# A change to a kernel

A Trainium2 kernel in raw Bass. Each change is traced through the code before it is run; then its result is given, and at the end why.

## The inputs

From the reference program:

~~~python
kernel_name = 'mk_xattn_ffn_d1_seqx_r2_9a7529'
~~~

The reference program's inputs, by name, type and shape:

~~~text
x: float32 [4, 1024, 512]
ctx_1024: float32 [4, 1024, 512]
L0_ffn_weight: float32 [512, 512]
~~~

## The kernel

This version passes the check below.

~~~python
from contextlib import ExitStack
import concourse.bass as bass
from concourse import mybir
ALU = mybir.AluOpType
ACT = mybir.ActivationFunctionType
AX_X = mybir.AxisListType.X
F32 = mybir.dt.float32
F32R = mybir.dt.float32r
BF16 = mybir.dt.bfloat16
P = 128
B, L, D = 4, 1024, 512
NT = L // P
NC = D // P
HD = D // 2
HALF = L // 2
HT = NT // 2
EPS = 1e-5
QPOS, QNEG = 7.0, -8.0
QMIN = 1e-5
ROUND = 1.5 * 2.0**23
CONSTS = 3 * 16
ITEMS = ([(j, P * j, HALF) for j in range(HT - 1)] + [(HT - 1, HALF - P, HALF + P)]
         + [(j, HALF, L) for j in range(HT - 1)] + [(HT - 1, HALF + P, L)] + [(j, P * j, L) for j in range(HT, NT)])
NI = len(ITEMS)
SLOTS = NT + 2
FRONT_A = [[(0, 5), (0, 6)], [(0, 7)], [(0, 9)], [(0, 10)], [(0, 11)], [], [], [],
           [(1, 0)], [(1, 2), (1, 3)]]
FRONT_B = [[], [(0, 8)], [], [], [], [], [], [],
           [(1, 1)], [(1, 4)]]
EARLY = 5
UNITS = [[], [], [0], [1], [2], [3, 4], [5, 6], [7], [], []]
POOL_UNITS = (4, 5)
NU = 2 * NC
AHEAD = 2
CUTS = (5, 3)
STATS_AHEAD = 4
def item_base(k):
    return sum(end - first for _, first, end in ITEMS[:k])
def item_of_tile(j, i):
    return next(k for k, (key, first, end) in enumerate(ITEMS) if key == j and first <= P * i < end)
def has_diagonal(k):
    return ITEMS[k][1] == P * ITEMS[k][0]
def diagonals_before(b, k):
    return NT * b + sum(has_diagonal(i) for i in range(k))
def build(nc, x_in, ctx_in, w_in, ident_in, had_in, mask_in, out):
    with ExitStack() as stack:
        def sb(name, shape, dt=F32):
            return stack.enter_context(nc.sbuf_tensor(name, shape, dt))
        def sem(name):
            return stack.enter_context(nc.semaphore(name))
        def bank(name):
            return stack.enter_context(nc.psum_tensor(name, [P, D], F32))
        ps_item = [bank(f"ps_item{i}") for i in range(2)]
        ps_att = [bank(f"ps_att{i}") for i in range(2)]
        ps_ut = bank("ps_ut")
        ps_had = bank("ps_had")
        ps_qt = stack.enter_context(nc.psum_tensor("ps_qt", [P, 2 * D], BF16))
        ps_ffn = bank("ps_ffn")
        ident = sb("ident", [P, P])
        ident_b = sb("ident_b", [P, P], BF16)
        had = sb("had", [P, P])
        had_r = sb("had_r", [P, 2, 2 * P], F32R)
        mask = sb("mask", [P, P])
        mean_scales = sb("mean_scales", [P, 2])
        minus_half = sb("minus_half", [P, 1])
        round_up = sb("round_up", [P, 1])
        eps = sb("eps", [P, 2])
        ones = sb("ones", [P, P])
        w_raw = sb("w_raw", [P, NC, D])
        w_abs = sb("w_abs", [P, NC])
        w_scale = sb("w_scale", [P, NC])
        w_thr = sb("w_thr", [P, NC])
        w_nthr = sb("w_nthr", [P, NC])
        w_below = sb("w_below", [P, NC, D], BF16)
        w_tern = sb("w_tern", [P, NC, D], BF16)
        w_diag = sb("w_diag", [P, NC, P])
        w_t = sb("w_t", [P, NC, D], BF16)
        w_row = sb("w_row", [P, D])
        kt_raw = sb("kt_raw", [P, NC, L])
        kt_hi = sb("kt_hi", [P, NC, L], F32R)
        kt_lo = sb("kt_lo", [P, NC, L], F32R)
        x_raw = sb("x_raw", [P, NT, D])
        q_hi = sb("q_hi", [P, NT, D], F32R)
        q_lo = sb("q_lo", [P, NT, D], F32R)
        a_hi = sb("a_hi", [P, item_base(NI)], F32R)
        a_lo = sb("a_lo", [P, item_base(NI)], F32R)
        q_full = sb("q_full", [P, 2, D])
        z = sb("z", [P, 4, D])
        u = sb("u", [P, 2, D])
        ut_hi = sb("ut_hi", [P, D], F32R)
        ut_lo = sb("ut_lo", [P, D], F32R)
        junk = sb("junk", [P, D])
        v = sb("v", [P, D])
        q_int = sb("q_int", [P, D], BF16)
        qt = sb("qt", [P, NC, P], BF16)
        y = sb("y", [P, 4, D])
        bn = sb("bn", [P, NT, 6])
        mv = sb("mv", [P, NT, 2])
        var_eps = sb("var_eps", [P, NT])
        rstd = sb("rstd", [P, NT])
        z_sum = sb("z_sum", [P, NT])
        z_mean = sb("z_mean", [P, NT, 2])
        z_sq = sb("z_sq", [P, NT])
        z_sq_eps = sb("z_sq_eps", [P, NT])
        z_rstd = sb("z_rstd", [P, NT])
        h_max = sb("h_max", [P, NT])
        h_top = sb("h_top", [P, NT])
        h_inv = sb("h_inv", [P, NT])
        q_inv = sb("q_inv", [P, NT])
        q_scale = sb("q_scale", [P, NT])
        const_in = sem("const_in")
        weight_in = [sem(f"weight_in{k}") for k in range(NC)]
        kt_in = [sem(f"kt_in{n}") for n in range(NU)]
        x_in_sem = [sem(f"x_in{j}") for j in range(NT)]
        stored = [sem(f"stored{i}") for i in range(4)]
        item_done = sem("item_done")
        att_done = sem("att_done")
        ut_done = sem("ut_done")
        had_done = sem("had_done")
        qt_done = sem("qt_done")
        ffn_done = sem("ffn_done")
        wt_done = sem("wt_done")
        w_row_sum = sem("w_row_sum")
        kt_hi_done = sem("kt_hi_done")
        w_abs_done = sem("w_abs_done")
        w_diag_done = sem("w_diag_done")
        w_row_done = sem("w_row_done")
        wt_copied = sem("wt_copied")
        item_hi = sem("item_hi")
        q_hi_done = sem("q_hi_done")
        sq_done = sem("sq_done")
        ut_hi_done = sem("ut_hi_done")
        v_done = sem("v_done")
        had_r_done = sem("had_r_done")
        ones_done = sem("ones_done")
        ident_b_done = sem("ident_b_done")
        kt_lo_done = [sem(f"kt_lo_done{half}") for half in range(2)]
        masked = sem("masked")
        item_lo = sem("item_lo")
        bn_done = sem("bn_done")
        mv_done = sem("mv_done")
        q_done = sem("q_done")
        z_done = sem("z_done")
        z_mean_done = sem("z_mean_done")
        lower_done = sem("lower_done")
        ut_lo_done = sem("ut_lo_done")
        max_done = sem("max_done")
        top_done = sem("top_done")
        inv_done = sem("inv_done")
        q_inv_done = sem("q_inv_done")
        clipped = sem("clipped")
        qt_copied = sem("qt_copied")
        y_scaled = sem("y_scaled")
        w_scale_done = sem("w_scale_done")
        w_thr_done = sem("w_thr_done")
        w_below_done = sem("w_below_done")
        w_tern_done = sem("w_tern_done")
        pool_const = sem("pool_const")
        var_eps_done = sem("var_eps_done")
        rstd_done = sem("rstd_done")
        q_lo_done = sem("q_lo_done")
        x_sum_done = sem("x_sum_done")
        upper_done = sem("upper_done")
        z_eps_done = sem("z_eps_done")
        z_rstd_done = sem("z_rstd_done")
        y_done = sem("y_done")
        kt_chunks = ctx_in.rearrange("b (c p) t -> p (b c) t", p=P)
        w_rows = w_in.rearrange("(k p) i -> p k i", p=P)
        x_rows = x_in.rearrange("b (j p) d -> p (b j) d", p=P)
        out_rows = out.rearrange("b (j p) d -> p (b j) d", p=P)
        def f32(ap):
            return ap.bitcast(F32)
        def unit(n):
            half, c = divmod(n, NC)
            return c, slice(HALF * half, HALF * half + HALF)
        def item_parts(k):
            _, first, end = ITEMS[k]
            cols = slice(item_base(k), item_base(k + 1))
            return ps_item[k % 2][:, 0:end - first], a_hi[:, cols], a_lo[:, cols]
        wt_banks = [ps_qt[:], ps_had[:].bitcast(BF16)]
        block = stack.enter_context(nc.Block())
        @block.sync
        def _(sp):
            def load_kt(b, n):
                c, rows = unit(n)
                sp.dma_start(kt_raw[:, c:c + 1, rows], kt_chunks[:, bass.ds(NC * b + c, 1), rows]).then_inc(kt_in[n], 16)
            def load_x(b, j):
                sp.dma_start(x_raw[:, j:j + 1, :], x_rows[:, bass.ds(NT * b + j, 1), :]).then_inc(x_in_sem[j], 16)
            def batch(b, last):
                for s in range(SLOTS):
                    if not last and s < 2:
                        sp.wait_ge(kt_lo_done[s], NC * b + NC)
                        for n in range(NC * s, NC * s + NC):
                            load_kt(b + 1, n)
                    if not last and s < NT:
                        sp.wait_ge(z_done, NT * b + s + 1)
                        load_x(b + 1, s)
                    if s >= 3:
                        i = s - 3
                        sp.wait_ge(y_done, NT * b + i + 1)
                        sp.dma_start(out_rows[:, bass.ds(NT * b + i, 1), :], y[:, i % 4:i % 4 + 1, :]).then_inc(
                            stored[i % 4], 16)
                i = NT - 1
                sp.wait_ge(y_done, NT * b + i + 1)
                sp.dma_start(out_rows[:, bass.ds(NT * b + i, 1), :], y[:, i % 4:i % 4 + 1, :]).then_inc(
                    stored[i % 4], 16)
            for n in range(NC):
                load_kt(0, n)
            sp.dma_start(ident[:], ident_in).then_inc(const_in, 16)
            sp.dma_start(had[:], had_in).then_inc(const_in, 16)
            sp.dma_start(mask[:], mask_in).then_inc(const_in, 16)
            load_x(0, 0)
            for k in range(NC):
                sp.dma_start(w_raw[:, k:k + 1, :], w_rows[:, k:k + 1, :]).then_inc(weight_in[k], 16)
            for n in range(NC, NU):
                load_kt(0, n)
            load_x(0, 1)
            for j in range(2, NT):
                load_x(0, j)
            with sp.Fori(0, B - 1) as b:
                batch(b, False)
            batch(B - 1, True)
            for i in range(4):
                sp.wait_ge(stored[i], 16 * B * NT // 4)
        @block.tensor
        def _(pe):
            def item(b, k):
                j, first, end = ITEMS[k]
                ps = ps_item[k % 2]
                at_start = isinstance(b, int) and b == 0
                if not (at_start and k == 0):
                    pe.wait_ge(kt_lo_done[0], NC * b + NC)
                if end > HALF:
                    pe.wait_ge(kt_lo_done[1], NC * b + NC)
                if not (at_start and k < 2):
                    pe.wait_ge(item_lo, NI * b + k - 1)
                n = end - first
                steps = [(c, l, r) for l, r in ((kt_hi, kt_hi), (kt_hi, kt_lo), (kt_lo, kt_hi)) for c in range(NC)]
                for n_step, (c, l, r) in enumerate(steps):
                    if at_start and k == 0 and n_step < NC:
                        pe.wait_ge(kt_hi_done, c + 1)
                    elif at_start and k == 0 and n_step < 2 * NC:
                        pe.wait_ge(kt_lo_done[0], c + 1)
                    last = nc.tensor.matmul(ps[:, 0:n], l[:, c, P * j:P * j + P], r[:, c, first:end],
                                            start=(n_step == 0), stop=(n_step == len(steps) - 1))
                last.then_inc(item_done, 1)
            def attention(b, i, steps):
                if steps[0] == 0:
                    pe.wait_ge(item_lo, NI * b + max(item_of_tile(j, i) for j in range(i + 1)) + 1)
                    pe.wait_ge(q_lo_done, NT * b + i + 1)
                    pe.wait_ge(q_hi_done, NT * b + i + 1)
                for n in range(*steps):
                    j = n // 3
                    k = item_of_tile(j, i)
                    at = item_base(k) + P * i - ITEMS[k][1]
                    l, r = ((a_hi, q_hi), (a_hi, q_lo), (a_lo, q_hi))[n % 3]
                    last = nc.tensor.matmul(ps_att[i % 2][:], l[:, at:at + P], r[:, j, :],
                                            start=(n == 0), stop=(n == 3 * i + 2))
                if n == 3 * i + 2:
                    last.then_inc(att_done, 1)
            def transpose_u(b, i):
                pe.wait_ge(upper_done, NT * b + i + 1)
                pe.wait_ge(lower_done, NT * b + i + 1)
                for c in range(NC):
                    last = nc.tensor.transpose(ps_ut[:, P * c:P * c + P], u[:, i % 2, P * c:P * c + P], ident[:])
                last.then_inc(ut_done, 1)
            def hadamard(b, i):
                pe.wait_ge(ut_lo_done, NT * b + i + 1)
                for half in range(2):
                    out_cols = slice(2 * P * half, 2 * P * half + 2 * P)
                    for c in range(2):
                        cols = slice(P * (2 * half + c), P * (2 * half + c) + P)
                        nc.tensor.matmul(ps_had[:, out_cols], ut_hi[:, cols], had_r[:, c, :], start=(c == 0), stop=False)
                        last = nc.tensor.matmul(ps_had[:, out_cols], ut_lo[:, cols], had_r[:, c, :], start=False,
                                                stop=(c == 1))
                last.then_inc(had_done, 1)
            def transpose_q(b, i):
                pe.wait_ge(clipped, NT * b + i + 1)
                for c in range(NC):
                    last = nc.tensor.transpose(ps_qt[:, P * c:P * c + P], q_int[:, P * c:P * c + P], ident_b[:])
                last.then_inc(qt_done, 1)
            def ffn(b, i):
                pe.wait_ge(qt_copied, NT * b + i + 1)
                pe.wait_ge(y_scaled, NT * b + i)
                for c in range(NC):
                    last = nc.tensor.matmul(ps_ffn[:], qt[:, c, :], w_t[:, c, :], start=(c == 0), stop=(c == NC - 1))
                last.then_inc(ffn_done, 1)
            def front(b, items, last):
                for off, k in items:
                    if not (last and off):
                        item(b + off, k)
            def batch(b, last):
                for s in range(SLOTS):
                    total = 3 * (s + 1)
                    cuts = (total - sum(CUTS), total - CUTS[1], total) if 2 <= s < NT else (total, total, total)
                    if s == 0:
                        attention(b, s, (0, total))
                    front(b, FRONT_A[s], last)
                    if 0 < s < NT:
                        attention(b, s, (0, cuts[0]))
                    if 1 <= s <= NT:
                        transpose_u(b, s - 1)
                    if 2 <= s < NT:
                        attention(b, s, (cuts[0], cuts[1]))
                    if s >= 2:
                        transpose_q(b, s - 2)
                    if 2 <= s < NT:
                        attention(b, s, (cuts[1], cuts[2]))
                    front(b, FRONT_B[s], last)
                    if 1 <= s <= NT:
                        hadamard(b, s - 1)
                    if s >= 2:
                        ffn(b, s - 2)
            for k in range(4):
                item(0, k)
            for k in range(4, EARLY):
                item(0, k)
            pe.wait_ge(const_in, CONSTS)
            pe.wait_ge(ident_b_done, 1)
            pe.wait_ge(w_tern_done, NC)
            for c in range(NC):
                for k in range(NC):
                    last = nc.tensor.transpose(wt_banks[c // 2][:, D * (c % 2) + P * k:D * (c % 2) + P * k + P],
                                               w_tern[:, k, P * c:P * c + P], ident_b[:])
                if c % 2:
                    last.then_inc(wt_done, 1)
            pe.wait_ge(w_diag_done, NC)
            pe.wait_ge(ones_done, 1)
            for k in range(NC):
                last = nc.tensor.matmul(ps_ffn[:, P * k:P * k + P], ones[:], w_diag[:, k, :], start=True, stop=True)
            last.then_inc(w_row_sum, 1)
            pe.wait_ge(had_r_done, 4)
            with pe.Fori(0, B - 1) as b:
                batch(b, False)
            batch(B - 1, True)
        @block.scalar
        def _(act):
            def split_kt(b, n):
                c, rows = unit(n)
                if not (isinstance(b, int) and b == 0):
                    act.wait_ge(item_done, NI * (b - 1) + (NI if n >= NC else NI - HT))
                act.wait_ge(kt_in[n], 16 * b + 16)
                nc.scalar.copy(kt_hi[:, c, rows], kt_raw[:, c, rows]).then_inc(kt_hi_done, 1)
            def item(b, k):
                ps, hi, _ = item_parts(k)
                if has_diagonal(k):
                    act.wait_ge(masked, diagonals_before(b, k) + 1)
                else:
                    act.wait_ge(item_done, NI * b + k + 1)
                nc.scalar.copy(hi, ps).then_inc(item_hi, 1)
            def values_hi(b, i):
                act.wait_ge(q_done, NT * b + i + 1)
                nc.scalar.copy(q_hi[:, i, :], q_full[:, i % 2, :]).then_inc(q_hi_done, 1)
            def square(b, i):
                act.wait_ge(z_mean_done, NT * b + i + 1)
                nc.scalar.activation(junk[:], z[:, i % 4, :], ACT.Square, bias=z_mean[:, i, 0:1],
                                     accum_out=z_sq[:, i:i + 1]).then_inc(sq_done, 1)
            def split_u(b, i):
                act.wait_ge(ut_done, NT * b + i + 1)
                nc.scalar.copy(ut_hi[:], ps_ut[:]).then_inc(ut_hi_done, 1)
            def quantise(b, i):
                act.wait_ge(q_inv_done, NT * b + i + 1)
                nc.scalar.activation(v[:], ps_had[:], ACT.Identity, bias=round_up[:],
                                     scale=q_inv[:, i:i + 1]).then_inc(v_done, 1)
            def front(b, items, last):
                for off, k in items:
                    if not (last and off):
                        item(b + off, k)
            def batch(b, last):
                for s in range(SLOTS):
                    if 1 <= s <= NT:
                        square(b, s - 1)
                    if s >= 2:
                        quantise(b, s - 2)
                    front(b, FRONT_A[s], last)
                    if 1 <= s <= NT:
                        split_u(b, s - 1)
                    if not last:
                        for n in UNITS[s]:
                            split_kt(b + 1, n)
                    if s + AHEAD < NT:
                        values_hi(b, s + AHEAD)
                    if s >= NT and not last:
                        values_hi(b + 1, s - NT)
                    front(b, FRONT_B[s], last)
            for n in range(NC):
                split_kt(0, n)
            act.wait_ge(const_in, CONSTS)
            for at, sign in ((had_r[:, 0, 0:P], 1.0), (had_r[:, 0, P:2 * P], 1.0), (had_r[:, 1, 0:P], 1.0),
                             (had_r[:, 1, P:2 * P], -1.0)):
                nc.scalar.activation(at, had[:], ACT.Copy, scale=sign).then_inc(had_r_done, 1)
            for k in range(NC):
                act.wait_ge(weight_in[k], 16)
                nc.scalar.activation(w_below[:, k, :], w_raw[:, k, :], ACT.Abs, accum_out=w_abs[:, k:k + 1]).then_inc(w_abs_done, 1)
            item(0, 0)
            for n in range(NC, NU):
                split_kt(0, n)
            item(0, 1)
            values_hi(0, 0)
            item(0, 2)
            act.wait_ge(w_scale_done, NC)
            for k in range(NC):
                nc.scalar.mul(w_diag[:, k, :], ident[:], w_scale[:, k:k + 1]).then_inc(w_diag_done, 1)
            item(0, 3)
            item(0, 4)
            values_hi(0, 1)
            for half in range(2):
                act.wait_ge(wt_done, half + 1)
                nc.scalar.copy(w_t[:, 2 * half:2 * half + 2, :].rearrange("p c o -> p (c o)"), wt_banks[half]).then_inc(wt_copied, 1)
            act.wait_ge(w_row_sum, 1)
            nc.scalar.copy(w_row[:], ps_ffn[:]).then_inc(w_row_done, 1)
            act.wait_ge(pool_const, 4)
            with act.Fori(0, B - 1) as b:
                batch(b, False)
            batch(B - 1, True)
        @block.vector
        def _(dve):
            def split_kt(b, n):
                c, rows = unit(n)
                dve.wait_ge(kt_hi_done, NU * b + n + 1)
                nc.vector.tensor_tensor(kt_lo[:, c, rows], kt_raw[:, c, rows], f32(kt_hi[:, c, rows]),
                                        ALU.subtract).then_inc(kt_lo_done[n // NC], 1)
            def mask_item(b, k):
                if has_diagonal(k):
                    ps = item_parts(k)[0]
                    dve.wait_ge(item_done, NI * b + k + 1)
                    nc.vector.tensor_tensor(ps[:, 0:P], ps[:, 0:P], mask[:], ALU.mult).then_inc(masked, 1)
            def split_item(b, k):
                ps, hi, lo = item_parts(k)
                dve.wait_ge(item_hi, NI * b + k + 1)
                nc.vector.tensor_tensor(lo, ps, f32(hi), ALU.subtract).then_inc(item_lo, 1)
            def item(b, k):
                mask_item(b, k)
                split_item(b, k)
            def statistics(b, i):
                dve.wait_ge(x_in_sem[i], 16 * b + 16)
                nc.vector.bn_stats(bn[:, i, :], x_raw[:, i, :])
            def mean_variance(i):
                nc.vector.bn_aggr(mv[:, i, :], bn[:, i, :]).then_inc(mv_done, 1)
            def values(b, i):
                dve.wait_ge(rstd_done, NT * b + i + 1)
                if not (isinstance(b, int) and b == 0 and i < 2):
                    dve.wait_ge(x_sum_done, NT * b + i - 1)
                nc.vector.tensor_scalar(q_full[:, i % 2, :], x_raw[:, i, :], mv[:, i, 0:1], rstd[:, i:i + 1],
                                        ALU.subtract, ALU.mult).then_inc(q_done, 1)
            def residual(b, i):
                dve.wait_ge(att_done, NT * b + i + 1)
                dve.wait_ge(x_sum_done, NT * b + i + 1)
                nc.vector.scalar_tensor_tensor(out=z[:, i % 4, :], in0=ps_att[i % 2][:], scalar=1.0, in1=x_raw[:, i, :],
                                               op0=ALU.mult, op1=ALU.add,
                                               accum_out=z_sum[:, i:i + 1]).then_inc(z_done, 1)
            def means(b, i):
                dve.wait_ge(z_done, NT * b + i + 1)
                nc.vector.tensor_scalar(z_mean[:, i, :], mean_scales[:], z_sum[:, i:i + 1], None,
                                        ALU.mult).then_inc(z_mean_done, 1)
            def lower_half(b, i):
                dve.wait_ge(z_mean_done, NT * b + i + 1)
                nc.vector.scalar_tensor_tensor(out=u[:, i % 2, 0:HD], in0=z[:, i % 4, 0:HD],
                                               scalar=z_mean[:, i, 1:2], in1=z[:, i % 4, HD:D],
                                               op0=ALU.subtract, op1=ALU.add).then_inc(lower_done, 1)
            def split_u(b, i):
                dve.wait_ge(ut_hi_done, NT * b + i + 1)
                nc.vector.tensor_tensor(ut_lo[:], ps_ut[:], f32(ut_hi[:]), ALU.subtract).then_inc(ut_lo_done, 1)
            def row_scale(b, i):
                at = slice(i, i + 1)
                dve.wait_ge(had_done, NT * b + i + 1)
                nc.vector.tensor_reduce(h_max[:, at], ps_had[:], AX_X, ALU.max,
                                        apply_absolute_value=True).then_inc(max_done, 1)
                dve.wait_ge(max_done, NT * b + i + 1)
                dve.wait_ge(z_rstd_done, NT * b + i + 1)
                nc.vector.tensor_scalar(h_top[:, at], h_max[:, at], z_rstd[:, at], QMIN, ALU.mult,
                                        ALU.max).then_inc(top_done, 1)
                dve.wait_ge(top_done, NT * b + i + 1)
                nc.vector.reciprocal(h_inv[:, at], h_top[:, at]).then_inc(inv_done, 1)
                nc.vector.tensor_scalar(q_scale[:, at], h_top[:, at], 1.0 / QPOS, None, ALU.mult)
                dve.wait_ge(inv_done, NT * b + i + 1)
                nc.vector.tensor_scalar(q_inv[:, at], h_inv[:, at], z_rstd[:, at], QPOS, ALU.mult,
                                        ALU.mult).then_inc(q_inv_done, 1)
            def clip(b, i):
                dve.wait_ge(v_done, NT * b + i + 1)
                nc.vector.tensor_scalar(q_int[:], v[:], ROUND, QPOS, ALU.subtract, ALU.min).then_inc(clipped, 1)
            def copy_qt(b, i):
                dve.wait_ge(qt_done, NT * b + i + 1)
                nc.vector.tensor_scalar(qt[:], ps_qt[:, 0:D].rearrange("p (c t) -> p c t", c=NC), QNEG, None,
                                        ALU.max).then_inc(qt_copied, 1)
            def scale_ffn(b, i):
                dve.wait_ge(ffn_done, NT * b + i + 1)
                dve.wait_ge(stored[i % 4], 16 * (2 * b + i // 4))
                nc.vector.scalar_tensor_tensor(out=y[:, i % 4, :], in0=ps_ffn[:], scalar=q_scale[:, i:i + 1],
                                               in1=w_row[:], op0=ALU.mult, op1=ALU.mult).then_inc(y_scaled, 1)
            def front(b, items, last):
                for off, k in items:
                    if not (last and off):
                        item(b + off, k)
            late_item = FRONT_B[NT][0][1]
            def batch(b, last):
                for s in range(SLOTS):
                    i = s + STATS_AHEAD
                    if s == 0:
                        residual(b, s)
                        statistics(b, i)
                        means(b, s)
                        values(b, s + AHEAD)
                        lower_half(b, s)
                    if s >= 2:
                        row_scale(b, s - 2)
                    if s == SLOTS - 1 and not last:
                        split_item(b + 1, late_item)
                    units = [n for n in UNITS[s - 1] if n not in POOL_UNITS] if s and not last else []
                    items = [(b + off, k) for off, k in FRONT_A[s] if not (last and off)]
                    if s < NT:
                        for item_of in items:
                            mask_item(*item_of)
                    for n in units:
                        split_kt(b + 1, n)
                    if s == SLOTS - 1 and items:
                        mask_item(*items[0])
                    if s >= 2:
                        clip(b, s - 2)
                    if s == NT and items:
                        mask_item(*items[0])
                    if HT <= s < SLOTS - 1:
                        scale_ffn(b, s - 3)
                    for n_item, item_of in enumerate(items):
                        if s == SLOTS - 1 and n_item:
                            mask_item(*item_of)
                        split_item(*item_of)
                    if s == SLOTS - 1:
                        scale_ffn(b, s - 3)
                    if s == 1:
                        residual(b, s)
                        means(b, s)
                    if 1 <= s <= NT:
                        split_u(b, s - 1)
                    if s >= 2:
                        copy_qt(b, s - 2)
                    if s == 3:
                        scale_ffn(b, s - 3)
                    if 0 < s and i < NT:
                        statistics(b, i)
                    elif 0 < s < NT and not last:
                        statistics(b + 1, i - NT)
                    if 2 <= s < NT:
                        residual(b, s)
                        means(b, s)
                    if 0 < s and s + AHEAD < NT:
                        values(b, s + AHEAD)
                    if s >= NT and not last:
                        values(b + 1, s - NT)
                    if 0 < s < NT:
                        lower_half(b, s)
                    if s == NT and not last:
                        mask_item(b + 1, late_item)
                    else:
                        front(b, FRONT_B[s], last)
                    if i < NT or (s < NT and not last):
                        mean_variance(i % NT)
                scale_ffn(b, NT - 1)
            nc.vector.memset(mean_scales[:, 0:1], -1.0 / D)
            nc.vector.memset(mean_scales[:, 1:2], 2.0 / D)
            nc.vector.memset(ones[:], 1.0).then_inc(ones_done, 1)
            for n in range(NC):
                split_kt(0, n)
            dve.wait_ge(const_in, CONSTS)
            nc.vector.tensor_copy(ident_b[:], ident[:]).then_inc(ident_b_done, 1)
            def first_statistics(i):
                dve.wait_ge(x_in_sem[i], 16)
                nc.vector.bn_stats(bn[:, i, :], x_raw[:, i, :]).then_inc(bn_done, 1)
                dve.wait_ge(bn_done, i + 1)
                mean_variance(i)
            def below(k):
                at = slice(k, k + 1)
                dve.wait_ge(w_abs_done, k + 1)
                nc.vector.tensor_scalar(w_scale[:, at], w_abs[:, at], 1.0 / D, QMIN, ALU.mult, ALU.max).then_inc(w_scale_done, 1)
                dve.wait_ge(w_scale_done, k + 1)
                nc.vector.tensor_scalar(w_nthr[:, at], w_scale[:, at], -0.5, None, ALU.mult).then_inc(w_thr_done, 1)
                nc.vector.tensor_scalar(w_thr[:, at], w_scale[:, at], 0.5, None, ALU.mult).then_inc(w_thr_done, 1)
                dve.wait_ge(w_thr_done, 2 * k + 2)
                nc.vector.tensor_scalar(w_below[:, k, :], w_raw[:, k, :], w_nthr[:, at], None, ALU.is_lt).then_inc(w_below_done, 1)
            def ternary(k):
                dve.wait_ge(w_below_done, k + 1)
                nc.vector.scalar_tensor_tensor(out=w_tern[:, k, :], in0=w_raw[:, k, :], scalar=w_thr[:, k:k + 1],
                                               in1=w_below[:, k, :], op0=ALU.is_gt, op1=ALU.subtract).then_inc(w_tern_done, 1)
            first_statistics(0)
            below(0)
            values(0, 0)
            ternary(0)
            below(1)
            mask_item(0, 0)
            ternary(1)
            split_item(0, 0)
            below(2)
            mask_item(0, 1)
            for n in range(NC, NU):
                if n not in POOL_UNITS:
                    split_kt(0, n)
            split_item(0, 1)
            ternary(2)
            item(0, 2)
            below(3)
            ternary(3)
            item(0, 3)
            first_statistics(1)
            item(0, 4)
            values(0, 1)
            first_statistics(2)
            first_statistics(3)
            with dve.Fori(0, B - 1) as b:
                batch(b, False)
            batch(B - 1, True)
        @block.gpsimd
        def _(pool):
            def norm(b, i):
                at = slice(i, i + 1)
                pool.wait_ge(mv_done, NT * b + i + 1)
                nc.gpsimd.tensor_tensor(var_eps[:, at], mv[:, i, 1:2], eps[:, 0:1], ALU.add).then_inc(var_eps_done, 1)
                pool.wait_ge(var_eps_done, NT * b + i + 1)
                nc.gpsimd.tensor_tensor(rstd[:, at], var_eps[:, at], minus_half[:], ALU.pow).then_inc(rstd_done, 1)
            def values_lo(b, i):
                pool.wait_ge(q_hi_done, NT * b + i + 1)
                nc.gpsimd.tensor_tensor(q_lo[:, i, :], q_full[:, i % 2, :], f32(q_hi[:, i, :]),
                                        ALU.subtract).then_inc(q_lo_done, 1)
            def split_kt(b, n):
                c, rows = unit(n)
                pool.wait_ge(kt_hi_done, NU * b + n + 1)
                nc.gpsimd.tensor_tensor(kt_lo[:, c, rows], kt_raw[:, c, rows], f32(kt_hi[:, c, rows]),
                                        ALU.subtract).then_inc(kt_lo_done[n // NC], 1)
            def x_sum(b, i):
                pool.wait_ge(q_done, NT * b + i + 1)
                nc.gpsimd.tensor_tensor(x_raw[:, i, :], x_raw[:, i, :], q_full[:, i % 2, :], ALU.add).then_inc(x_sum_done, 1)
            def upper_half(b, i):
                pool.wait_ge(z_done, NT * b + i + 1)
                nc.gpsimd.tensor_tensor(u[:, i % 2, HD:D], z[:, i % 4, 0:HD], z[:, i % 4, HD:D],
                                        ALU.subtract).then_inc(upper_done, 1)
            def norm_z(b, i):
                at = slice(i, i + 1)
                pool.wait_ge(sq_done, NT * b + i + 1)
                nc.gpsimd.tensor_tensor(z_sq_eps[:, at], z_sq[:, at], eps[:, 1:2], ALU.add).then_inc(z_eps_done, 1)
                pool.wait_ge(z_eps_done, NT * b + i + 1)
                nc.gpsimd.tensor_tensor(z_rstd[:, at], z_sq_eps[:, at], minus_half[:], ALU.pow).then_inc(z_rstd_done, 1)
            def add_z(b, i):
                pool.wait_ge(y_scaled, NT * b + i + 1)
                nc.gpsimd.tensor_tensor(y[:, i % 4, :], y[:, i % 4, :], z[:, i % 4, :], ALU.add).then_inc(y_done, 1)
            def batch(b, last):
                for s in range(SLOTS):
                    if s + AHEAD < NT:
                        norm(b, s + AHEAD)
                    if s >= NT and not last:
                        norm(b + 1, s - NT)
                    if s + 1 < NT:
                        values_lo(b, s + 1)
                        x_sum(b, s + 1)
                    if s == SLOTS - 1 and not last:
                        values_lo(b + 1, 0)
                        x_sum(b + 1, 0)
                    if s and not last:
                        for n in UNITS[s - 1]:
                            if n in POOL_UNITS:
                                split_kt(b + 1, n)
                    if s >= 3:
                        add_z(b, s - 3)
                    if s < NT:
                        upper_half(b, s)
                        norm_z(b, s)
                add_z(b, NT - 1)
            nc.gpsimd.memset(minus_half[:], -0.5).then_inc(pool_const, 1)
            nc.gpsimd.memset(round_up[:], ROUND).then_inc(pool_const, 1)
            nc.gpsimd.memset(eps[:, 0:1], EPS).then_inc(pool_const, 1)
            nc.gpsimd.memset(eps[:, 1:2], D * EPS).then_inc(pool_const, 1)
            pool.wait_ge(pool_const, 4)
            norm(0, 0)
            for n in POOL_UNITS:
                split_kt(0, n)
            values_lo(0, 0)
            x_sum(0, 0)
            norm(0, 1)
            with pool.Fori(0, B - 1) as b:
                batch(b, False)
            batch(B - 1, True)
def kernel(x, ctx_1024, L0_ffn_weight):
    import numpy as np
    import concourse.bacc as bacc
    from concourse import mybir as mb
    from concourse.bass_utils import run_bass_kernel_spmd
    had = np.ones((1, 1), np.float32)
    while had.shape[0] < P:
        had = np.block([[had, had], [had, -had]])
    arrays = {
        "x_dram": np.ascontiguousarray(x),
        "ctx_dram": np.ascontiguousarray(np.transpose(ctx_1024, (0, 2, 1))),
        "weight_dram": np.ascontiguousarray(L0_ffn_weight),
        "ident_dram": np.eye(P, dtype=np.float32),
        "had_dram": np.ascontiguousarray(had, dtype=np.float32),
        "mask_dram": np.triu(np.ones((P, P), np.float32)),
    }
    nc = bacc.Bacc("TRN2", target_bir_lowering=False, num_devices=1)
    args = [nc.dram_tensor(n, a.shape, mb.dt.from_np(a.dtype), kind="ExternalInput").ap() for n, a in arrays.items()]
    out = nc.dram_tensor("out_dram", (B, L, D), mb.dt.float32, kind="ExternalOutput").ap()
    build(nc, *args, out)
    r = run_bass_kernel_spmd(nc, [arrays], core_ids=[0])
    return r.results[0]["out_dram"]
~~~

## The check

Each version is built for the chip and then run in the instruction-level simulator with its race detector on. The run must end, and the outputs must be finite and agree with the reference within bounds. A version can fail by a data race, a semaphore race, a deadlock, NaN or inf, wrong values, a read of memory that it has not written, or a refusal by the build. The simulator fills memory that was never written with NaN and refuses most reads of bytes that still belong to an earlier tile.

## Change 1, to the kernel above

~~~diff
--- before.py
+++ after.py
@@ -151,6 +151,7 @@
         clipped = sem("clipped")
         qt_copied = sem("qt_copied")
         y_scaled = sem("y_scaled")
+        last_y_done = sem("last_y_done")
         w_scale_done = sem("w_scale_done")
         w_thr_done = sem("w_thr_done")
         w_below_done = sem("w_below_done")
@@ -177,6 +178,8 @@
             _, first, end = ITEMS[k]
             cols = slice(item_base(k), item_base(k + 1))
             return ps_item[k % 2][:, 0:end - first], a_hi[:, cols], a_lo[:, cols]
+        def had_bank(b, i):
+            return ps_item[0] if isinstance(b, int) and (b, i) == (B - 1, NT - 1) else ps_had
         wt_banks = [ps_qt[:], ps_had[:].bitcast(BF16)]
         block = stack.enter_context(nc.Block())
         @block.sync
@@ -201,7 +204,10 @@
                         sp.dma_start(out_rows[:, bass.ds(NT * b + i, 1), :], y[:, i % 4:i % 4 + 1, :]).then_inc(
                             stored[i % 4], 16)
                 i = NT - 1
-                sp.wait_ge(y_done, NT * b + i + 1)
+                if last:
+                    sp.wait_ge(last_y_done, 1)
+                else:
+                    sp.wait_ge(y_done, NT * b + i + 1)
                 sp.dma_start(out_rows[:, bass.ds(NT * b + i, 1), :], y[:, i % 4:i % 4 + 1, :]).then_inc(
                     stored[i % 4], 16)
             for n in range(NC):
@@ -270,8 +276,8 @@
                     out_cols = slice(2 * P * half, 2 * P * half + 2 * P)
                     for c in range(2):
                         cols = slice(P * (2 * half + c), P * (2 * half + c) + P)
-                        nc.tensor.matmul(ps_had[:, out_cols], ut_hi[:, cols], had_r[:, c, :], start=(c == 0), stop=False)
-                        last = nc.tensor.matmul(ps_had[:, out_cols], ut_lo[:, cols], had_r[:, c, :], start=False,
+                        nc.tensor.matmul(had_bank(b, i)[:, out_cols], ut_hi[:, cols], had_r[:, c, :], start=(c == 0), stop=False)
+                        last = nc.tensor.matmul(had_bank(b, i)[:, out_cols], ut_lo[:, cols], had_r[:, c, :], start=False,
                                                 stop=(c == 1))
                 last.then_inc(had_done, 1)
             def transpose_q(b, i):
@@ -300,6 +306,8 @@
                         attention(b, s, (0, cuts[0]))
                     if 1 <= s <= NT:
                         transpose_u(b, s - 1)
+                    if s == NT and last:
+                        hadamard(b, s - 1)
                     if 2 <= s < NT:
                         attention(b, s, (cuts[0], cuts[1]))
                     if s >= 2:
@@ -307,7 +315,7 @@
                     if 2 <= s < NT:
                         attention(b, s, (cuts[1], cuts[2]))
                     front(b, FRONT_B[s], last)
-                    if 1 <= s <= NT:
+                    if 1 <= s < NT or (s == NT and not last):
                         hadamard(b, s - 1)
                     if s >= 2:
                         ffn(b, s - 2)
@@ -360,7 +368,7 @@
                 nc.scalar.copy(ut_hi[:], ps_ut[:]).then_inc(ut_hi_done, 1)
             def quantise(b, i):
                 act.wait_ge(q_inv_done, NT * b + i + 1)
-                nc.scalar.activation(v[:], ps_had[:], ACT.Identity, bias=round_up[:],
+                nc.scalar.activation(v[:], had_bank(b, i)[:], ACT.Identity, bias=round_up[:],
                                      scale=q_inv[:, i:i + 1]).then_inc(v_done, 1)
             def front(b, items, last):
                 for off, k in items:
@@ -370,10 +378,12 @@
                 for s in range(SLOTS):
                     if 1 <= s <= NT:
                         square(b, s - 1)
+                    if s == NT and last:
+                        split_u(b, s - 1)
                     if s >= 2:
                         quantise(b, s - 2)
                     front(b, FRONT_A[s], last)
-                    if 1 <= s <= NT:
+                    if 1 <= s < NT or (s == NT and not last):
                         split_u(b, s - 1)
                     if not last:
                         for n in UNITS[s]:
@@ -464,7 +474,7 @@
             def row_scale(b, i):
                 at = slice(i, i + 1)
                 dve.wait_ge(had_done, NT * b + i + 1)
-                nc.vector.tensor_reduce(h_max[:, at], ps_had[:], AX_X, ALU.max,
+                nc.vector.tensor_reduce(h_max[:, at], had_bank(b, i)[:], AX_X, ALU.max,
                                         apply_absolute_value=True).then_inc(max_done, 1)
                 dve.wait_ge(max_done, NT * b + i + 1)
                 dve.wait_ge(z_rstd_done, NT * b + i + 1)
@@ -515,6 +525,8 @@
                         split_kt(b + 1, n)
                     if s == SLOTS - 1 and items:
                         mask_item(*items[0])
+                    if s == NT and last:
+                        split_u(b, s - 1)
                     if s >= 2:
                         clip(b, s - 2)
                     if s == NT and items:
@@ -530,7 +542,7 @@
                     if s == 1:
                         residual(b, s)
                         means(b, s)
-                    if 1 <= s <= NT:
+                    if 1 <= s < NT or (s == NT and not last):
                         split_u(b, s - 1)
                     if s >= 2:
                         copy_qt(b, s - 2)
@@ -556,6 +568,10 @@
                     if i < NT or (s < NT and not last):
                         mean_variance(i % NT)
                 scale_ffn(b, NT - 1)
+                if last:
+                    i = NT - 1
+                    dve.wait_ge(y_scaled, NT * b + i + 1)
+                    nc.vector.tensor_tensor(y[:, i % 4, :], y[:, i % 4, :], z[:, i % 4, :], ALU.add).then_inc(last_y_done, 1)
             nc.vector.memset(mean_scales[:, 0:1], -1.0 / D)
             nc.vector.memset(mean_scales[:, 1:2], 2.0 / D)
             nc.vector.memset(ones[:], 1.0).then_inc(ones_done, 1)
@@ -662,7 +678,8 @@
                     if s < NT:
                         upper_half(b, s)
                         norm_z(b, s)
-                add_z(b, NT - 1)
+                if not last:
+                    add_z(b, NT - 1)
             nc.gpsimd.memset(minus_half[:], -0.5).then_inc(pool_const, 1)
             nc.gpsimd.memset(round_up[:], ROUND).then_inc(pool_const, 1)
             nc.gpsimd.memset(eps[:, 0:1], EPS).then_inc(pool_const, 1)
~~~

### Trace

1. The hunks, in diff order.
- New semaphore `last_y_done`.
- `had_bank(b, i)`: `ps_item[0]` for the integer pair (3, 7), else `ps_had`.
- SP: the last store of the last batch waits for `last_y_done` 1 instead of `y_done` 32.
- PE `hadamard` writes `had_bank(b, i)`.
- PE batch: in the last batch `hadamard(3, 7)` moves to just after `transpose_u(3, 7)` at s=8, ahead of `transpose_q(3, 6)`.
- ACT `quantise` reads `had_bank`; `split_u(3, 7)` moves ahead of `quantise(3, 6)`.
- DVE `row_scale` reads `had_bank`; `split_u(3, 7)` moves ahead of `clip(3, 6)`.
- DVE tail: a new wait for `y_scaled` 32 and a new add of z into y slot 3, which increments `last_y_done`.
- Pool: `add_z(3, 7)` is gone from the last batch.

2. Bank selection. Inside `Fori`, b is not an int, so `isinstance(b, int) and ...` stops before the comparison and gives `ps_had`. `batch(B - 1, True)` passes the integer 3. The writer, `row_scale` and `quantise` all call the same function, so for i=7 all three name `ps_item[0]`, and for i=6 all name `ps_had`. Both banks are [128, 512] F32, one full 2 KiB bank, so `out_cols` 0:256 and 256:512 fit.

3. Is `ps_item[0]` still in use when `hadamard(3, 7)` writes it? ITEMS has 3+1+3+1+4 = 12 entries, so NI=12. Even k uses bank 0, and its last user in batch 3 is k=10, from `FRONT_A[3]`. The entries with off=1 at s=8 and 9 are skipped by `if not (last and off)`. Readers of item 10 are the DVE mask, the ACT copy and DVE `split_item`, the last incrementing `item_lo` to 36+11 = 47. PE `attention(3, 7)` at s=7 starts with a wait for `item_lo` of 36 + max(item_of_tile) + 1; tile (7, 7) is k=11, so 48. `split_item` itself waits for `item_hi`, so the ACT read is covered too. PE meets this wait before s=8. The bank is free, with no collision.

4. Accumulation flags in the borrowed bank. Each half is four matmuls, the first with `start=(c == 0)` true. The Trainium skill's PSUM page says that such a start clears the written bits of the whole bank. Half 0 is complete before half 1 starts, so its finished data stays and half 1 accumulates in its own columns. Nothing adds to half 0 again, so its values hold.

5. Does the early hadamard lose an order that the old place gave? Formerly `clipped` 31, waited in `transpose_q(3, 6)`, proved that ACT had read `ps_had` for tile 6. The new write is not to `ps_had`, so that proof is not needed. Downstream, `had_done` 32 no longer implies that `transpose_q(3, 6)` has read `q_int`. `clip(3, 7)` overwrites `q_int` at s=9; before it, DVE at s=8 runs `copy_qt(3, 6)`, which waits for `qt_done` 31. That closes it. For `qt`, `copy_qt(3, 7)` waits for `qt_done` 32, issued by PE after `ffn(3, 6)`.

6. ACT `split_u(3, 7)` overwrites `ut_hi`, which `hadamard(3, 6)` reads. Formerly `quantise(3, 6)` ran first and carried `had_done` 31 through `q_inv_done`. Now only `ut_done` 32 stands before the write. PE program order is `hadamard(3, 6)`, `ffn(3, 5)`, then `transpose_u(3, 7)`, whose last transpose increments `ut_done`. The Trainium skill's TensorE page says that matmuls start and complete in program order, and that an increment on the last one is sound; a transpose is a matmul in transpose mode. So `ut_done` 32 follows the tile-6 reads. DVE's tile-6 read of `ut_hi` was waited for by PE as `ut_lo_done` 31 in `hadamard(3, 6)`, also ahead of that transpose. Closed.

7. `ut_lo` and `ps_ut`. DVE writes `ut_lo` for tile 7 after `row_scale(3, 6)`, which waits for `had_done` 31, so the old PE reads are over. `transpose_u(3, 7)` overwrites `ps_ut` after PE waited for `ut_lo_done` 31. ACT then DVE read `ps_ut` for tile 7, the second after `ut_hi_done` 32, so the two engines never share the bank at once.

8. Can s=8 deadlock?
- PE `transpose_u(3, 7)` needs `upper_done` and `lower_done` 32, both from s=7 work.
- ACT: `square(3, 7)` needs `z_mean_done` 32, from DVE s=7; then `split_u` needs `ut_done` 32.
- DVE: `row_scale(3, 6)` needs `had_done` 31 (PE s=7) and `z_rstd_done` 31 (Pool s=6); then `split_u` needs `ut_hi_done` 32.
- PE `hadamard(3, 7)` gets `ut_lo_done` 32.
- ACT `quantise(3, 6)` has `q_inv_done` 31, DVE `clip` gets `v_done` 31, and PE `transpose_q` gets `clipped` 31.
- `scale_ffn(3, 5)` needs `ffn_done` 30, from PE s=7; `copy_qt(3, 6)` gets `qt_done` 31, and `ffn(3, 6)` has `y_scaled` 30.
No cycle. Each moved call runs exactly once: for s=8, `1 <= s < NT` is false and `not last` is false, so the late copy is skipped. In the looped batches only the late copy runs.

9. s=9. `row_scale(3, 7)` waits for `had_done` 32 and reads `ps_item[0]`; `quantise(3, 7)` reads it after `q_inv_done` 32, which follows the reduce through `max_done`, `top_done` and `inv_done`. `v` is overwritten after `clip(3, 6)`, which stands ahead of `row_scale(3, 7)` on DVE; is program order there enough? PE's `transpose_q(3, 6)` waited for `clipped` 31, and `copy_qt(3, 6)` on DVE waited for the resulting `qt_done` 31. So the clip was complete.

10. The final add. `scale_ffn(3, 7)` waits for `stored[3]` of 16*(6+1) = 112, the seventh store of slot 3, then writes y slot 3 and makes `y_scaled` 32. The new add waits for exactly 32, so its read-after-write has a semaphore. z slot 3 was written by `residual(3, 7)`, and `means` waited for `z_done` 32 on DVE. Pool may be adding into y slot 2 for tile 6, which is other bytes. All operands are F32 SBUF on 128 partitions starting at partition 0, legal on DVE with both inputs in one quadrant. The sum is the same y+z.

11. Stores. Pool raises `y_done` to 31 in batch 3; SP's waits inside the loop reach 24+6+1 = 31. The last store waits for `last_y_done` 1, whose sole increment is the add. `stored[3]` still receives eight stores, 128 = 16*4*8/4. No other wait needs `y_done` 32. Fewer than 100 semaphores are named against the 256 on the core, of which some are reserved, and no tensor is added.

12. Semaphore races. `had_done`, `ut_done`, `ut_hi_done` and `ut_lo_done` each keep one incrementing engine in unchanged sequence. `had_done` 32 cannot come before DVE has passed its wait for 31, because it needs `ut_lo_done` 32 from a later DVE instruction.

13. Forecast: a pass. The riskiest access is the hadamard write into `ps_item[0]`, closed by `attention(3, 7)` waiting for `item_lo` 48. Next is the early `ut_hi` overwrite, closed by `ut_done` 32 and TensorE's in-order completion.

Verdict before the run: it passes the check (chance of passing: 93 in 100).

### Result

The version passed the check.

## Why change 1 passed

A near version failed with a data race:

~~~text
PsumBankConflict: PSUM bank conflict (core 0): PE WRITE(ps_had) and the earlier Activation READ(ps_had) both use PSUM bank 5, partitions 0-31, and nothing orders them: the earlier instruction is Activation instruction #222 and engine PE is only synchronized with Activation instructions through #221.
Prior Instruction I-1721 : ACT Activation wait:S[q_inv_done]>=31 out=[dt.float32@v_set:[[512, 128], [1, 512]]] in=[dt.float32@ps_had_set:[[512, 128], [1, 512]], dt.float32@round_up_set:[[1, 128], [1, 1]], dt.float32@q_inv_set+6:[[8, 128], [1, 1]], 0] func=ActivationFunctionType.Identity  update:S[v_done]++1
[cut]
~~~

From that version to this one:

~~~diff
--- before.py
+++ after.py
@@ -179,4 +179,6 @@
             cols = slice(item_base(k), item_base(k + 1))
             return ps_item[k % 2][:, 0:end - first], a_hi[:, cols], a_lo[:, cols]
+        def had_bank(b, i):
+            return ps_item[0] if isinstance(b, int) and (b, i) == (B - 1, NT - 1) else ps_had
         wt_banks = [ps_qt[:], ps_had[:].bitcast(BF16)]
         block = stack.enter_context(nc.Block())
@@ -275,6 +277,6 @@
                     for c in range(2):
                         cols = slice(P * (2 * half + c), P * (2 * half + c) + P)
-                        nc.tensor.matmul(ps_had[:, out_cols], ut_hi[:, cols], had_r[:, c, :], start=(c == 0), stop=False)
-                        last = nc.tensor.matmul(ps_had[:, out_cols], ut_lo[:, cols], had_r[:, c, :], start=False,
+                        nc.tensor.matmul(had_bank(b, i)[:, out_cols], ut_hi[:, cols], had_r[:, c, :], start=(c == 0), stop=False)
+                        last = nc.tensor.matmul(had_bank(b, i)[:, out_cols], ut_lo[:, cols], had_r[:, c, :], start=False,
                                                 stop=(c == 1))
                 last.then_inc(had_done, 1)
@@ -367,5 +369,5 @@
             def quantise(b, i):
                 act.wait_ge(q_inv_done, NT * b + i + 1)
-                nc.scalar.activation(v[:], ps_had[:], ACT.Identity, bias=round_up[:],
+                nc.scalar.activation(v[:], had_bank(b, i)[:], ACT.Identity, bias=round_up[:],
                                      scale=q_inv[:, i:i + 1]).then_inc(v_done, 1)
             def front(b, items, last):
@@ -473,5 +475,5 @@
                 at = slice(i, i + 1)
                 dve.wait_ge(had_done, NT * b + i + 1)
-                nc.vector.tensor_reduce(h_max[:, at], ps_had[:], AX_X, ALU.max,
+                nc.vector.tensor_reduce(h_max[:, at], had_bank(b, i)[:], AX_X, ALU.max,
                                         apply_absolute_value=True).then_inc(max_done, 1)
                 dve.wait_ge(max_done, NT * b + i + 1)
~~~

The easiest break was the early `hadamard(3, 7)`. It now stands before `transpose_q(3, 6)`, whose wait for `clipped` 31 used to prove that ACT had finished reading `ps_had` for tile 6.

The near version's message shows the gap. PE's write of `ps_had` meets Activation #222, which waits for `q_inv_done` 31 and reads `ps_had`; that is `quantise(3, 6)`. PE was synchronized only through #221. Because `split_u(3, 7)` now precedes that quantise on ACT, `ut_lo_done` 32 says nothing about the quantise.

`had_bank` removes the shared bank. For (3, 7) the matmuls, `row_scale` and `quantise` all name `ps_item[0]`, while tile 6 stays in `ps_had`.

The borrowed bank is free. Its last user is item 10, and PE had already waited for `item_lo` 48 in `attention(3, 7)`. That count follows the mask, the ACT copy and the DVE split of items 10 and 11.

The rule, from the message and from the Trainium skill's PSUM page, is that two engines' accesses to one bank and quadrant must be ordered. The page counts a TensorE write against a ScalarE read as a collision on the chip. Neither version's chip behaviour was run.

The trace in hindsight. The forecast was right. Steps 3 and 5 decided it: step 5 saw that `clipped` 31 had been the proof for `ps_had`, and step 3 closed the new bank with `item_lo` 48. Steps 6, 7 and 9 rightly closed the other reuses opened by the move: `ut_hi`, `ut_lo`, `ps_ut` and `v`. Recounted: NI is 12, item 10 brings `item_lo` to 47, `stored[3]` is awaited at 112, and `y_done` ends at 31. The pass settles, for the simulator, the doubts about a cycle at s=8 and about the DVE add with `last_y_done`. No step rested on left-out lines.

To carry over. When a PSUM write is moved ahead of a wait, find which other engine's read of that bank the wait had proved finished. If the write is sent to another bank, check that every reader follows it there and that the bank's last reader is already waited for.
